# A change to a kernel

A Trainium2 kernel in raw Bass. Each change is traced through the code before it is run; then its result is given, and at the end why.

## The inputs

From the reference program:

~~~python
kernel_name = 'mk_lm_tower_d1_tok_ids4096_r4_ade688'
~~~

The reference program's inputs, by name, type and shape:

~~~text
x: int32 [16, 512]
L0_tok_W: float32 [1024, 4100]
L0_tok_b: float32 [1024]
L0_attn_Win: float32 [128, 1024]
L0_attn_bin: float32 [128]
L0_attn_ln1_w: float32 [4, 128]
L0_attn_ln1_b: float32 [4, 128]
L0_attn_phz_re: float32 [4, 128]
L0_attn_phz_im: float32 [4, 128]
L0_attn_lc_re: float32 [4, 128]
L0_attn_lc_im: float32 [4, 128]
L0_attn_sc_lin: float32 [4, 128]
L0_attn_ln2_w: float32 [4, 128]
L0_attn_ln2_b: float32 [4, 128]
L0_attn_W1: float32 [4, 512, 128]
L0_attn_b1: float32 [4, 512]
L0_attn_W2: float32 [4, 128, 512]
L0_attn_b2: float32 [4, 128]
L0_attn_lnl_w: float32 [128]
L0_attn_lnl_b: float32 [128]
L0_attn_Wout: float32 [1024, 128]
L0_attn_bout: float32 [1024]
L0_ffn_W: float32 [1024, 1024]
L0_ffn_bias: float32 [1024]
L0_ffn_A: float32 [16, 16, 1024]
L0_ffn_Bf: float32 [16, 1024, 16]
L0_ffn_coeffs: float32 [16]
L0_ffn_scales: float32 [16]
~~~

## The kernel

This version passes the check below. Parts that the changes do not touch are left out, as marked.

~~~python
import concourse.bass as bass
from concourse import mybir
from contextlib import ExitStack
P = 128
ABSMAX = bass.bass_isa.ReduceOp.absmax
VOCAB, DIM, DFF, DEPTH = 1024, 128, 512, 4
NSEQ, SEQ = 16, 512
ORDER = 4
EXP = 16 * 16
TILES = NSEQ * SEQ // P
TPS = SEQ // P
STEPS = 2 * TPS
ROUNDS = NSEQ // 2
ROWS = ORDER * (VOCAB + 1)
EPS = 1e-5
ZUP = 256.0
# ... lines 17 to 25 left out
def program(nc, idx, tok_wt, tok_w, cols, tok_b, win, bin_, w1t, w2t, woutt, bout, ffn_wt, ffn_bias,
            lora_a, lora_bt, out, ptab, tok3):
    f32, f16, bf16, i32 = mybir.dt.float32, mybir.dt.float16, mybir.dt.bfloat16, mybir.dt.int32
    u32 = mybir.dt.uint32
    ALU, ACT, AX = mybir.AluOpType, mybir.ActivationFunctionType, mybir.AxisListType
    HV = VOCAB // 2
    VC = VOCAB // P
    FC = DFF // P
    KC = EXP // P
    ctx = ExitStack()
    with ctx:
        def sb(name, shape, dt=f32):
            return ctx.enter_context(nc.sbuf_tensor(name, shape, dt))
        def pb(name, shape, dt=f32):
            return ctx.enter_context(nc.psum_tensor(name, shape, dt))
        def sem(name):
            return ctx.enter_context(nc.semaphore(name))
        ident = sb("ident", [P, P])
        ident16 = sb("ident16", [P, P], f16)
        ones_b = sb("ones_b", [P, P], bf16)
        par = sb("par", [P, PWIDTH])
        idx_sb = sb("idx_sb", [P, TILES, ORDER + 1], i32)
        idx_now = sb("idx_now", [P, ORDER + 1], i32)
        idx_first = sb("idx_first", [P, STEPS, ORDER + 1], i32)
        eps_t = sb("eps_t", [P, TPS])
        mhalf = sb("mhalf", [P, TPS])
        w1h = sb("w1h", [P, DEPTH * DFF], f16)
        w1l = sb("w1l", [P, DEPTH * DFF], f16)
        w2 = sb("w2", [P, DEPTH, FC, DIM])
        woh = sb("woh", [P, VOCAB], f16)
        wol = sb("wol", [P, VOCAB], f16)
        weh = sb("weh", [P, VC, VOCAB], f16)
        wel = sb("wel", [P, VC, VOCAB], f16)
        bias_parts = sb("bias_parts", [P, VOCAB], bf16)
# ... lines 60 to 62 left out
        bo_row = sb("bo_row", [P, VOCAB])
        bin_row = sb("bin_row", [P, DIM])
        sm = sb("sm", [P, 96])
        G = sb("G", [P, STEPS, VOCAB])
        H1 = sb("H1", [P, STEPS, VOCAB])
        pacc = sb("pacc", [P, STEPS, DIM])
        h = [sb("hA", [P, TPS, DIM]), sb("hB", [P, TPS, DIM])]
# ... lines 70 to 72 left out
        fz = sb("fz", [P, SEQ])
        fzh = sb("fzh", [P, SEQ], f16)
        fzl = sb("fzl", [P, SEQ], f16)
        fg = sb("fg", [P, FC, SEQ])
        fy = sb("fy", [P, SEQ])
        lzf = sb("lzf", [P, P])
        lzh = [sb("lzhA", [P, SEQ], f16), sb("lzhB", [P, SEQ], f16)]
        lzl = [sb("lzlA", [P, SEQ], f16), sb("lzlB", [P, SEQ], f16)]
# ... lines 81 to 88 stand in the diff
        mv = {n: sb("mv_" + n, [P, TPS, 2]) for n in "cfle"}
        ve = {n: sb("ve_" + n, [P, TPS]) for n in "cfle"}
        rs = {n: sb("rs_" + n, [P, TPS]) for n in "cfle"}
        st["i"], mv["i"] = sb("st_i", [P, STEPS, 12]), sb("mv_i", [P, STEPS, 2])
        ve["i"], rs["i"] = sb("ve_i", [P, STEPS]), sb("rs_i", [P, STEPS])
        TC = pb("TC", [P, SEQ])
        TF = pb("TF", [P, SEQ])
# ... lines 96 to 102 stand in the diff
        win_sb = conv[:, 4:6, :].rearrange("p a b -> p (a b)")
        tokb_row = w2[:, 0:2, :, :].rearrange("p a b c -> p (a b c)")
        tok3s = [w[:, :, :].rearrange("p a b -> p (a b)").bitcast(f32).rearrange("p (t v) -> p t v", t=4) for w in (weh, wel)]
        winT = ezT[0][:, :, :].rearrange("p a b -> p (a b)").bitcast(f32).rearrange("p (v d) -> p v d", v=VC)
        w1f = G[:, 4:6, :].rearrange("p a b -> p (a b)")
        wof, bfs = G[:, 6, :], G[:, 7, :]
        bh = G[:, 4, 0:HV].bitcast(bf16)
        la = conv[:, 0:4, :].rearrange("p a b -> p (a b)").rearrange("p (k i) -> p k i", k=KC)
# ... lines 111 to 120 left out
        wmaxp = S(70, 3)
        stw, mvw = S(74, 12), S(86, 2)
        t4, = (S(88),)
        def pcol(name, n=0, w=1):
            return par[:, PCOLS[name][0] + n:PCOLS[name][0] + n + w]
        s_par, s_idx, s_rows, s_win, s_w1, s_wo, s_w2, s_weff, s_lora, s_bo = (
            sem(n) for n in ("par_in", "idx_in", "rows_in", "win_in", "w1_in", "wo_in", "w2_in",
                             "ffnw_in", "lora_in", "bout_in"))
        s_wblk = [sem("wblk_in0"), sem("wblk_in1")]
        s_const = sem("consts")
        s_id16 = sem("ident16_done")
        s_idx2 = sem("idx_offset")
        s_dv = sem("dve_setup")
        s_lo_chain = sem("vector_setup_chain")
        s_pl = sem("pool_setup")
        s_rad = sem("radius")
        s_pmag = sem("magnitude")
        s_winc, s_winp, s_winT, s_bpp, s_bp = (sem(n) for n in (
            "win_centred", "win_transposed", "win_t_copied", "bp_product", "bp_done"))
        s_ptp, s_pte, s_ptt, s_ptr = (sem(n) for n in (
            "ptab_product", "ptab_evacuated", "ptab_turned", "ptab_rows"))
        s_ptd = [sem("ptab_out0"), sem("ptab_out1")]
        s_ptl = sem("ptab_out_last")
        s_b1m, s_bom, s_lom = sem("b1_product"), sem("bo_product"), sem("lora_product")
        s_lad, s_max, s_red = sem("lora_added"), sem("wmax_part"), sem("wmax_all")
        s_hi, s_lo = sem("w_hi"), sem("w_lo")
        s_scaled = sem("w_scale")
        s_setup = sem("vector_ready")
        s_t3i, s_t3a, s_t3o = sem("tok3_in"), sem("tok3_added"), sem("tok3_out")
        s_gT, s_gP = sem("g_token_sum"), sem("g_projected_sum")
        s_ix, s_mv = sem("idx_now_ready"), sem("h1_moved")
        i_st, i_mv, i_ve, i_rs, i_h = (sem("in_" + n) for n in ("stats", "meanvar", "vareps", "rstd", "h"))
        c_st, c_mv, c_ve, c_rs, c_z, c_zT, c_x, c_rot, c_scan, c_prod, c_y, c_yT, c_h = (sem("conv_" + n) for n in (
            "stats", "meanvar", "vareps", "rstd", "z", "zT", "x", "rot", "scan", "prod", "y", "yT", "h"))
        f_st, f_mv, f_ve, f_rs, f_z, f_zT, f_zh, f_zl, f_f1, f_g, f_f2, f_y, f_yT, f_h = (sem("ffn_" + n) for n in (
# ... lines 156 to 163 stand in the diff
            if not (isinstance(v, int) and v <= 0):
                eng.wait_ge(s, v)
        def held(eng, v):
            return v if isinstance(v, int) else eng.to_reg(v)
        class Round:
            def __init__(self, p):
                n = p if isinstance(p, int) else 3
                self.p = p
                self.layers = n < ROUNDS
                self.first, self.n = n == 0, n
            def ffn(self, k):
                return 0 <= STEPS * self.n + k - 1 < STEPS * ROUNDS
            def end(self, k):
                return self.n >= 1 and k < STEPS
            def end_mm(self, k):
                return 0 <= STEPS * (self.n - 1) + k - 1 < TILES
            def end_late(self, k):
                return 0 <= STEPS * (self.n - 1) + k - 2 < TILES
            def gather(self, k):
                return STEPS <= STEPS * self.n + 7 + k < TILES
# ... lines 184 to 190 stand in the diff
            body(Round(0))
            body(Round(1))
            with eng.Fori(2, ROUNDS - 1) as p:
                body(Round(p))
            body(Round(ROUNDS - 1))
            body(Round(ROUNDS))
        block = ctx.enter_context(nc.Block())
        @block.sync
        def _(sp):
# ... lines 200 to 207 left out
            t3 = tok_wt[(ORDER - 1) * (VOCAB + 1):(ORDER - 1) * (VOCAB + 1) + VOCAB, :].rearrange("(g t p) v -> g p t v", p=P, t=4)
# ... lines 209 to 237 left out
            def body(r):
                for k in range(r.steps()):
                    if r.end_late(k):
                        tau = STEPS * (r.p - 1) + k - 2
                        sp.wait_ge(e_out, 2 * tau + 2)
                        sp.dma_start(out[bass.ds(tau * P, P), HV:VOCAB], oh[:, :]).then_inc(s_out_b, 16)
                    if r.end_mm(k):
                        tau = STEPS * (r.p - 1) + k - 1
                        sp.wait_ge(e_out, 2 * tau + 1)
                        sp.dma_start(out[bass.ds(tau * P, P), 0:HV], h2[(k - 1) % 2][:, 0:HV]).then_inc(s_out[(k - 1) % 2], 16)
# ... lines 248 to 256 left out
        def _(pool):
            nc.gpsimd.memset(ident[:, :], 0.0).then_inc(s_pl, 1)
# ... lines 259 to 262 left out
            nc.gpsimd.affine_select(out=ident[:, :], in_=ident[:, :], compare_op=ALU.not_equal, fill=1.0, base=0,
# ... lines 264 to 279 left out
            def first_tokens(s):
                for k in range(ORDER):
                    if k == ORDER - 1:
                        pool.wait_ge(s_t3o, 32)
                    after(pool, s_gT, 16 * TPS * (ORDER * s + k))
                    for t in range(TPS * s, TPS * s + TPS):
# ... lines 286 to 290 left out
            for k in range(ORDER):
                last = ((k + 1) * (VOCAB + 1) - 1) // 512
# ... lines 293 to 295 left out
                pool.wait_ge(s_ptd[0], 16 * min(last // 2 + 1, 4))
                pool.wait_ge(s_ptd[1], 16 * min((last + 1) // 2, 4))
                if last == 8:
                    pool.wait_ge(s_ptl, 16)
                after(pool, s_gP, 16 * STEPS * k)
                for t in range(STEPS):
                    if k == ORDER - 1 and t == TPS:
                        pool.wait_ge(s_gP, 16 * (STEPS * k + TPS))
                    gather_proj(t, idx_first[:, t, k:k + 1], k == 0, (k + 1) * (VOCAB + 1))
            def rstd(n, tiles, mvsem, vesem, rssem, v, at=0):
                q = slice(at, at + tiles)
                pool.wait_ge(mvsem, v + 1)
                nc.gpsimd.tensor_tensor(ve[n][:, q], mv[n][:, q, 1], eps_t[:, 0:tiles], ALU.add).then_inc(vesem, 1)
                pool.wait_ge(vesem, v + 1)
                nc.gpsimd.tensor_tensor(rs[n][:, q], ve[n][:, q], mhalf[:, 0:tiles], ALU.pow).then_inc(rssem, 1)
            for t in range(TPS):
                rstd("i", 1, i_mv, i_ve, i_rs, t, t)
            def body(r):
                p = r.p
                for k in range(STEPS):
                    def gather_round(kk):
                        if not r.gather(k):
                            return
                        tau, slot = STEPS * p + 7 + k, (7 + k) % STEPS
                        before = held(pool, 64 * tau + 16 * kk)
# ... lines 321 to 324 left out
                        if kk == 0:
                            nc.gpsimd.tensor_copy(idx_now[:, :], idx_sb[:, bass.ds(tau, 1), :].rearrange("p a b -> p (a b)")).then_inc(s_ix, 1)
                            moved, used = held(pool, tau - STEPS + 1), held(pool, 2 * (p if k else p - 1) + slot // TPS + 1)
                            copied = held(pool, tau - STEPS + 1)
                            pool.wait_ge(s_const, 2)
                            pool.wait_ge(s_ix, copied)
                            pool.wait_ge(s_mv, moved)
                            pool.wait_ge(i_h, used)
                        gather_tok(slot, idx_now[:, :], kk)
                        gather_proj(slot, idx_now[:, kk:kk + 1], kk == 0)
# ... lines 335 to 345 stand in the diff
                        u, L = STEPS * p + k, k // 2
                        pool.wait_ge(c_x, u + 1)
                        after(pool, c_y, u)
                        nc.gpsimd.tensor_tensor(cxc, cx, cosT[:, L, :], ALU.mult).then_inc(c_rot, 1)
                        nc.gpsimd.tensor_tensor(cxs, cx, sinT[:, L, :], ALU.mult).then_inc(c_rot, 1)
                    gather_round(1)
                    if r.end(k):
# ... lines 353 to 362 stand in the diff
            act.wait_ge(s_winp, 1)
            nc.scalar.activation(winT.rearrange("p v d -> p (v d)"), FO[:, :], ACT.Copy).then_inc(s_winT, 1)
            act.wait_ge(s_pmag, 1)
            nc.scalar.activation(rad, mag, ACT.Tanh).then_inc(s_rad, 1)
            def high(dst, src, n):
                nc.scalar.activation(dst, src, ACT.Identity, scale=wsc[:, n:n + 1]).then_inc(s_hi, 1)
            def rows_copied(b):
# ... lines 370 to 373 left out
                if b < 8:
                    nc.scalar.activation(pt_rows[b % 2].rearrange("p t d -> p (t d)"), (TC, TF)[b % 2][:, :], ACT.Copy).then_inc(s_ptr, 1)
                else:
                    nc.scalar.activation(pt_rows[0][0:w, 0, :], TC[0:w, 0:P], ACT.Copy).then_inc(s_ptr, 1)
            act.wait_ge(s_bp, 1)
            for b in range(9):
# ... lines 380 to 383 left out
                nc.scalar.activation(ptT[b % 2][:, 0:n], F1[b % 2][:, 0:n], ACT.Identity, bias=bp4).then_inc(s_pte, 1)
                if b >= 1:
                    rows_copied(b - 1)
                if b == 2:
                    act.wait_ge(s_scaled, 1)
                    for v in range(VC):
# ... lines 390 to 396 left out
            def body(r):
                p = r.p
                for k in range(STEPS):
                    u, uf, tau, L, Lf = STEPS * p + k, STEPS * p + k - 1, STEPS * (p - 1) + k, k // 2, (k - 1) % STEPS // 2
                    if r.layers:
                        act.wait_ge(c_zT, u + 1)
                        after(act, c_yT, u)
                        nc.scalar.activation(cx, TC[:, :], ACT.Silu, bias=pcol("ln1_b", L), scale=pcol("ln1_w", L)).then_inc(c_x, 1)
                    if r.ffn(k):
# ... lines 406 to 436 stand in the diff
            mm = nc.tensor.matmul
            def turn(dst, src, n, idt=None):
                idt = ident if idt is None else idt
                for t in range(n):
                    last = nc.tensor.transpose(dst[:, P * t:P * t + P], src[:, P * t:P * t + P], idt[:, :])
                return last
            pe.wait_ge(s_const, 2)
            pe.wait_ge(s_winc, 1)
            turn(FO, win_sb, VC).then_inc(s_winp, 1)
            pe.wait_ge(s_winT, 1)
            pe.wait_ge(s_par, 16)
            for v in range(VC):
                last = mm(TC[:, 0:1], winT[:, v, :], pcol("tok_b", v), start=v == 0, stop=v == VC - 1)
            last.then_inc(s_bpp, 1)
            pe.wait_ge(s_bp, 1)
            pe.wait_ge(s_lad, 1)
            pe.wait_ge(s_lora, 32)
            for v in range(VC):
                for n in range(2):
# ... lines 456 to 458 left out
                    for q in range(KC):
                        last = mm(F1[n][:, :], la[:, q, P * v:P * v + P], lb[:, q, n * HV:n * HV + HV],
                                  start=q == 0, stop=q == KC - 1)
                    last.then_inc(s_lom, 1)
            pe.wait_ge(s_w1, 16)
            for L in range(DEPTH):
                for c in range(FC):
                    n = FC * L + c
                    last = mm(FO[:, n:n + 1], w1f[:, P * n:P * n + P], pcol("ln2_b", L), start=True, stop=True)
            last.then_inc(s_b1m, 1)
            pe.wait_ge(s_wo, 16)
            pe.wait_ge(s_dv, 3)
            for n in range(2):
                last = mm(FW[:, n * HV:n * HV + HV], lnlb, wof[:, n * HV:n * HV + HV], start=True, stop=True)
            last.then_inc(s_bom, 1)
            def turn_block(b):
# ... lines 475 to 477 left out
                dst = (TC, TF)[b % 2]
                if b < 8:
                    turn(dst, ptT[b % 2], 4).then_inc(s_ptt, 1)
                else:
                    w = ROWS - 8 * 512
                    nc.tensor.transpose(dst[0:w, 0:P], ptT[b % 2][:, 0:w], ident[:, :]).then_inc(s_ptt, 1)
            pe.wait_ge(s_lad, 2 * VC + 1)
            for b in range(9):
# ... lines 486 to 488 left out
                for half in range(2):
                    pe.wait_ge(s_wblk[half], 16 * (b + 1))
                    for v in range(4):
                        last = mm(F1[b % 2][:, 0:n], winT[:, 4 * half + v, :], wblk[half][:, v, 0:n],
                                  start=half == 0 and v == 0, stop=half == 1 and v == 3)
                    last.then_inc(s_ptp, 1)
# ... lines 495 to 500 left out
            def split3(dst, wh, wl, ah, al, start, stop):
                mm(dst, wh, ah, start=start, stop=False)
                mm(dst, wl, ah, start=False, stop=False)
                return mm(dst, wh, al, start=False, stop=stop)
            def body(r):
                p = r.p
                for k in range(STEPS + 1 if r.n == ROUNDS else STEPS):
                    u, uf, tau, Lf = STEPS * p + k, STEPS * p + k - 1, STEPS * (p - 1) + k, (k - 1) % STEPS // 2
# ... lines 509 to 536 stand in the diff
                        for v in range(VC):
                            zT = ezT[(k - 1) % 2]
                            zh, zl = zT[:, 0, P * v:P * v + P], zT[:, 1, P * v:P * v + P]
                            mm(FO[:, o], zh, weh[:, v, o], start=False, stop=False)
# ... lines 541 to 557 stand in the diff
                        up(1)
# ... lines 559 to 583 stand in the diff
            V = nc.vector
            done = [0]
            def chain(ins):
                done[0] += 1
                ins.then_inc(s_lo_chain, 1)
                dve.wait_ge(s_lo_chain, done[0])
            dve.wait_ge(s_par, 16)
            chain(V.tensor_tensor(t1, pcol("phz_re", 0, 4), pcol("phz_re", 0, 4), ALU.mult))
# ... lines 592 to 594 left out
            chain(V.bn_stats(stw[:, 0:6], win_sb[:, 0:HV]))
            chain(V.bn_stats(stw[:, 6:12], win_sb[:, HV:VOCAB]))
            chain(V.bn_aggr(mvw, stw))
            V.tensor_scalar(win_sb, win_sb, mvw[:, 0:1], None, ALU.subtract).then_inc(s_winc, 1)
            chain(V.tensor_tensor(lw, pcol("coeffs", 0, 2), pcol("scales", 0, 2), ALU.mult))
            dve.wait_ge(s_lora, 32)
            chain(V.tensor_scalar(lb[:, 0, :], lb[:, 0, :], lw[:, 0:1], None, ALU.mult))
            V.tensor_scalar(lb[:, 1, :], lb[:, 1, :], lw[:, 1:2], None, ALU.mult).then_inc(s_lad, 1)
            dve.wait_ge(s_idx, 16)
            for k in range(ORDER):
                V.tensor_scalar(idx_sb[:, :, k], idx_sb[:, :, k], float(k * (VOCAB + 1)), None, ALU.add).then_inc(s_idx2, 1)
            dve.wait_ge(s_const, 2)
            V.tensor_copy(ident16[:, :], ident[:, :]).then_inc(s_id16, 1)
            V.tensor_copy(lnlb, pcol("lnl_b").to_broadcast([P, P])).then_inc(s_dv, 2)
            dve.wait_ge(s_bpp, 1)
            V.tensor_scalar(bp4, TC[:, 0:1], 0.25, None, ALU.mult).then_inc(s_bp, 1)
            dve.wait_ge(s_rows, 32)
            for n in range(2):
                dve.wait_ge(s_t3i, 32)
                bb = tokb_row.rearrange("p (o v) -> p o v", o=1).to_broadcast([P, 4, VOCAB])
                V.tensor_tensor(tok3s[n], tok3s[n], bb, ALU.add).then_inc(s_t3a, 1)
            dve.wait_ge(s_weff, 16)
            for v in range(VC):
                for n in range(2):
                    c = 2 * v + n
                    dve.wait_ge(s_lom, c + 1)
                    o = weff[:, v, n * HV:n * HV + HV]
                    V.tensor_tensor(o, o, F1[n][:, :], ALU.add).then_inc(s_lad, 1)
            dve.wait_ge(s_lad, 2 * VC + 1)
# ... lines 624 to 631 left out
            chain(V.tensor_tensor(bo_row[:, :], bo_row[:, :], FW[:, :], ALU.add))
            chain(V.tensor_scalar(wof, wof, pcol("lnl_w"), None, ALU.mult))
            V.tensor_reduce(wmaxp[:, 2:3], wof, AX.X, ALU.max, apply_absolute_value=True).then_inc(s_max, 1)
            def scale(n):
                dve.wait_ge(s_red, n + 1)
                chain(V.tensor_scalar(wmax[:, n:n + 1], wmax[:, n:n + 1], 1e-30, None, ALU.max))
                chain(V.tensor_scalar(wds[:, n:n + 1], wmax[:, n:n + 1], 1.0 / (WUP * ZUP), None, ALU.mult))
# ... lines 639 to 641 left out
            for n in range(3):
                scale(n)
            for v in range(VC):
                dve.wait_ge(s_hi, 1 + v)
                chain(V.scalar_tensor_tensor(out=wel[:, v, :], in0=weff[:, v, :], scalar=wsc[:, 0:1], in1=weh[:, v, :],
                                             op0=ALU.mult, op1=ALU.subtract))
            dve.wait_ge(s_hi, VC + 1)
            chain(V.scalar_tensor_tensor(out=w1l[:, :], in0=w1f, scalar=wsc[:, 1:2], in1=w1h[:, :], op0=ALU.mult, op1=ALU.subtract))
            dve.wait_ge(s_hi, VC + 2)
            chain(V.scalar_tensor_tensor(out=wol[:, :], in0=wof, scalar=wsc[:, 2:3], in1=woh[:, :], op0=ALU.mult, op1=ALU.subtract))
            chain(V.tensor_scalar(bfs, bfs, wsc[:, 0:1], ZUP, ALU.mult, ALU.mult))
            for q in range(3):
                chain(V.tensor_copy(bh, bfs))
                if q == 0:
                    chain(V.tensor_scalar(bias_parts[:, :], bh, ident[:, 0:1], None, ALU.mult))
                else:
                    chain(V.scalar_tensor_tensor(out=bias_parts[:, :], in0=bh, scalar=ident[:, q:q + 1], in1=bias_parts[:, :],
                                                 op0=ALU.mult, op1=ALU.add))
                if q < 2:
                    chain(V.tensor_tensor(bfs, bfs, bh, ALU.subtract))
# ... lines 662 to 677 left out
            chain(V.tensor_tensor(u0r, t1, t2, ALU.subtract))
# ... lines 679 to 685 left out
            while m < SEQ:
# ... lines 687 to 691 left out
                chain(V.tensor_tensor(cosT[:, :, m:2 * m], tmp[0][:, :, 0:m], tmp[1][:, :, 0:m], ALU.subtract))
# ... lines 693 to 698 left out
                chain(V.tensor_tensor(cs1, t1, t2, ALU.subtract))
# ... lines 700 to 708 left out
            def norm_stats(n, src, tiles, width, s_stat, s_mean, v):
                parts = max(1, width // 512)
                for t in range(tiles):
                    for q in range(parts):
                        w = width // parts
                        last = V.bn_stats(st[n][:, t, 6 * q:6 * q + 6], src(t)[:, q * w:q * w + w])
                last.then_inc(s_stat, 1)
                done_v = held(dve, v + 1)
                dve.wait_ge(s_const, 2)
                dve.wait_ge(s_stat, done_v)
                for t in range(tiles):
                    last = V.bn_aggr(mv[n][:, t, :], st[n][:, t, 0:6 * parts])
                last.then_inc(s_mean, 1)
            def normalise(n, dst, hs):
                for t in range(TPS):
                    last = V.tensor_scalar(dst[:, P * t:P * t + P], hs[:, t, :], mv[n][:, t, 0:1], rs[n][:, t:t + 1],
                                           ALU.subtract, ALU.mult)
                return last
            def tile_stats(slot, tau):
                whole = STEPS * ORDER * 16
                dve.wait_ge(s_gT, whole // 2 if isinstance(tau, int) and tau < TPS else
                            whole if isinstance(tau, int) and tau < STEPS else 64 * tau + 64)
                for q in range(2):
                    last = V.bn_stats(st["i"][:, slot, 6 * q:6 * q + 6], G[:, slot, q * HV:q * HV + HV])
                last.then_inc(i_st, 1)
                done_v = held(dve, tau + 1)
# ... lines 735 to 737 left out
            for t in range(TPS):
                tile_stats(t, t)
            for b in range(2):
                dve.wait_ge(s_ptd[b], 64)
            dve.wait_ge(s_ptl, 16)
            def body(r):
                p = r.p
                for k in range(r.steps()):
                    u, uf, tau, L, Lf = STEPS * p + k, STEPS * p + k - 1, STEPS * (p - 1) + k, k // 2, (k - 1) % STEPS // 2
# ... lines 747 to 757 stand in the diff
                        dve.wait_ge(i_rs, TPS * v + TPS)
                        after(dve, l_z, v - 1)
                        for t in range(TPS):
                            slot = TPS * k + t
                            last = V.scalar_tensor_tensor(out=hc[:, t, :], in0=pacc[:, slot, :], scalar=rs["i"][:, slot:slot + 1],
                                                          in1=bin_row[:, :], op0=ALU.mult, op1=ALU.add)
                        last.then_inc(i_h, 1)
                    if layers:
                        if k < 2:
                            dve.wait_ge(i_h, 2 * p + k + 1)
# ... lines 768 to 790 stand in the diff
                        after(dve, s_out_b, 16 * te)
                        V.scalar_tensor_tensor(out=oh[:, :], in0=FO[:, HV:VOCAB], scalar=wds[:, 0:1], in1=h2[k % 2][:, HV:VOCAB],
                                               op0=ALU.mult, op1=ALU.add).then_inc(e_out, 1)
                    if end:
                        dve.wait_ge(e_wo, tau + 1)
                        if not (r.n == 1 and k < 2):
                            dve.wait_ge(s_out[k % 2], 16 * ((STEPS // 2) * (p - 1) + k // 2))
                            dve.wait_ge(e_out, 2 * tau - 2)
                        dve.wait_ge(s_mv, tau + 1)
                        V.scalar_tensor_tensor(out=h2[k % 2], in0=FW[:, :], scalar=wds[:, 2:3], in1=H1[:, k, :],
                                               op0=ALU.mult, op1=ALU.add).then_inc(e_h2, 1)
                        dve.wait_ge(e_h2, tau + 1)
                        norm_stats("e", lambda t: h2[k % 2], 1, VOCAB, e_st, e_mv, tau)
                    if ffn:
                        dve.wait_ge(f_zh, uf + 1)
# ... lines 806 to 811 stand in the diff
                        rb = rad[:, L:L + 1].to_broadcast([P, SEQ])
                        for n, (src, dst, u0) in enumerate(((cxc, cur, u0r), (cxs, cui, u0i))):
                            dve.wait_ge(c_rot, 2 * u + n + 1)
# ... lines 815 to 821 stand in the diff
                            dve.wait_ge(c_scan, 2 * u + n + 1)
                            V.scalar_tensor_tensor(out=dst, in0=src, scalar=pcol("sc_lin", L), in1=tab[:, L, :],
                                                   op0=ALU.mult, op1=ALU.mult).then_inc(c_prod, 1)
                        dve.wait_ge(c_prod, 2 * u + 2)
# ... lines 826 to 839 stand in the diff
                        V.tensor_tensor(flat(hc), flat(hc), TC[:, :], ALU.add).then_inc(c_h, 1)
# ... lines 841 to 852 stand in the diff
           L0_attn_b1, L0_attn_W2, L0_attn_b2, L0_attn_lnl_w, L0_attn_lnl_b, L0_attn_Wout, L0_attn_bout, L0_ffn_W,
           L0_ffn_bias, L0_ffn_A, L0_ffn_Bf, L0_ffn_coeffs, L0_ffn_scales):
    import numpy as np
    import concourse.bacc as bacc
    from concourse.bass_utils import run_bass_kernel_spmd
    a = lambda v: np.asarray(v)
    c = np.ascontiguousarray
    xs = a(x)
    ctxs = np.stack([np.pad(xs, ((0, 0), (s, 0)), constant_values=VOCAB)[:, :SEQ] for s in (3, 2, 1, 0, 0)], -1)
# ... lines 862 to 874 left out
    arrays = {
# ... lines 876 to 878 left out
        "w2t": c(a(L0_attn_W2).transpose(0, 2, 1).reshape(DEPTH, DFF // P, P, DIM).transpose(2, 0, 1, 3)),
        "woutt": c(a(L0_attn_Wout).T), "bout": c(a(L0_attn_bout)), "ffn_wt": chunks(a(L0_ffn_W).T), "ffn_bias": c(a(L0_ffn_bias)),
        "lora_a": chunks(a(L0_ffn_A).reshape(EXP, VOCAB)),
        "lora_bt": chunks(c(a(L0_ffn_Bf).transpose(0, 2, 1)).reshape(EXP, VOCAB)),
# ... lines 883 to 885 left out
    out = nc.dram_tensor("out", (NSEQ * SEQ, VOCAB), mybir.dt.float32, kind="ExternalOutput").ap()
    ptab = nc.dram_tensor("ptab", (ROWS, DIM), mybir.dt.float32, kind="Internal").ap()
    tok3 = nc.dram_tensor("tok3", (VOCAB, VOCAB), mybir.dt.float32, kind="Internal").ap()
    program(nc, *args, out, ptab, tok3)
    r = run_bass_kernel_spmd(nc, [arrays], core_ids=[0])
    return r.results[0]["out"].reshape(NSEQ, SEQ, VOCAB)
~~~

## The check

Each version is built for the chip and then run in the instruction-level simulator with its race detector on. The run must end, and the outputs must be finite and agree with the reference within bounds. A version can fail by a data race, a semaphore race, a deadlock, NaN or inf, wrong values, a read of memory that it has not written, or a refusal by the build. The simulator fills memory that was never written with NaN and refuses most reads of bytes that still belong to an earlier tile.

## Change 1, to the kernel above

~~~diff
--- before.py
+++ after.py
@@ -81,8 +81,6 @@
         AR = sb("AR", [P, 4 * VOCAB])
         h2 = [AR[:, 0:VOCAB], AR[:, VOCAB:2 * VOCAB]]
         ez = AR[:, 2 * VOCAB:3 * VOCAB]
-        ezh = AR[:, 3 * VOCAB:3 * VOCAB + HV].bitcast(f16)
-        ezl = AR[:, 3 * VOCAB + HV:4 * VOCAB].bitcast(f16)
         ezT = [sb("ezT0", [P, 2, VOCAB], f16), sb("ezT1", [P, 2, VOCAB], f16)]
         oh = sb("oh", [P, HV])
         st = {n: sb("st_" + n, [P, TPS, 12]) for n in "cfle"}
@@ -96,7 +94,6 @@
         F1 = [pb("F1a", [P, SEQ]), pb("F1b", [P, SEQ])]
         FO = pb("FO", [P, VOCAB])
         FW = pb("FW", [P, VOCAB])
-        FT = [FW[:, n * HV:n * HV + HV].bitcast(f16) for n in range(2)]
         wblk = [AR[:, 2048 * n:2048 * n + 2048].rearrange("p (v j) -> p v j", v=4) for n in range(2)]
         ptT = [fg[:, n, :] for n in range(2)]
         pt_rows = [fz[:, :].rearrange("p (t d) -> p t d", t=4), fy[:, :].rearrange("p (t d) -> p t d", t=4)]
@@ -156,8 +153,8 @@
             "stats", "meanvar", "vareps", "rstd", "z", "zT", "zh", "zl", "f1", "g", "f2", "y", "yT", "h"))
         l_st, l_mv, l_ve, l_rs, l_z, l_zT, l_zh, l_zl = (sem("last_" + n) for n in (
             "stats", "meanvar", "vareps", "rstd", "z", "zT", "zh", "zl"))
-        e_wo, e_h2, e_st, e_mv, e_ve, e_rs, e_z, e_zh, e_zl, e_T, e_zT, e_mm, e_out = (sem("end_" + n) for n in (
-            "wo", "h2", "stats", "meanvar", "vareps", "rstd", "z", "zh", "zl", "turned", "zT", "mm", "out"))
+        e_wo, e_h2, e_st, e_mv, e_ve, e_rs, e_z, e_zh, e_zl, e_T, e_mm, e_out = (sem("end_" + n) for n in (
+            "wo", "h2", "stats", "meanvar", "vareps", "rstd", "z", "zh", "zl", "turned", "mm", "out"))
         s_out = [sem("out_dma0"), sem("out_dma1")]
         s_out_b = sem("out_dma_second_half")
         def after(eng, s, v):
@@ -184,7 +181,7 @@
             def stats(self, k):
                 return STEPS <= STEPS * self.n + 6 + k < TILES
             def last(self, k):
-                return k == 7 and self.layers or k == 0 and self.n >= 1
+                return k < 2 and self.n >= 1
             def steps(self):
                 return STEPS + 2 if self.n == ROUNDS else STEPS
         def rounds(eng, body):
@@ -335,11 +332,15 @@
                     if r.first and k == 1:
                         for t in range(TPS, STEPS):
                             rstd("i", 1, i_mv, i_ve, i_rs, t, t)
-                    if r.stats(k) and k < 2:
+                    if r.last(k):
+                        rstd("l", TPS, l_mv, l_ve, l_rs, 2 * (p - 1) + k)
+                    if r.stats(k) and k == 1:
                         rstd("i", 1, i_mv, i_ve, i_rs, STEPS * p + 6 + k, (6 + k) % STEPS)
+                    if r.last(k) and r.ffn(k):
+                        rstd("f", TPS, f_mv, f_ve, f_rs, STEPS * p + k - 1)
                     if r.layers:
                         rstd("c", TPS, c_mv, c_ve, c_rs, STEPS * p + k)
-                    if r.ffn(k):
+                    if r.ffn(k) and not r.last(k):
                         rstd("f", TPS, f_mv, f_ve, f_rs, STEPS * p + k - 1)
                     gather_round(0)
                     if r.layers:
@@ -353,10 +354,8 @@
                         rstd("e", 1, e_mv, e_ve, e_rs, STEPS * (p - 1) + k)
                     gather_round(2)
                     gather_round(3)
-                    if r.stats(k) and k >= 2:
+                    if r.stats(k) and k != 1:
                         rstd("i", 1, i_mv, i_ve, i_rs, STEPS * p + 6 + k, (6 + k) % STEPS)
-                    if r.last(k):
-                        rstd("l", TPS, l_mv, l_ve, l_rs, 2 * p - (k == 0))
             rounds(pool, body)
         @block.scalar
         def _(act):
@@ -406,31 +405,27 @@
                         act.wait_ge(f_zT, uf + 1)
                         after(act, f_f1, 4 * uf)
                         nc.scalar.activation(fzh[:, :], TF[:, :], ACT.Copy, scale=ZUP).then_inc(f_zh, 1)
+                    if r.last(k):
+                        act.wait_ge(l_zT, 2 * (p - 1) + k + 1)
+                        if r.n >= 2:
+                            act.wait_ge(e_wo, STEPS * (p - 2) + TPS * (k + 1))
+                        nc.scalar.activation(lzh[k][:, :], TC[:, :], ACT.Copy, scale=ZUP).then_inc(l_zh, 1)
+                    if r.ffn(k):
                         for c in range(FC):
                             act.wait_ge(f_f1, 4 * uf + c + 1)
                             after(act, f_f2, uf)
                             nc.scalar.activation(fg[:, c, :], F1[c % 2][:, :], ACT.Silu, bias=b1p[:, FC * Lf + c:FC * Lf + c + 1],
                                                  scale=wds[:, 1:2]).then_inc(f_g, 1)
                     if r.end(k):
-                        act.wait_ge(e_z, tau + 1)
-                        after(act, e_T, 2 * tau)
-                        nc.scalar.activation(ezh, ez, ACT.Copy, scale=ZUP).then_inc(e_zh, 1)
+                        act.wait_ge(e_T, tau + 1)
+                        after(act, e_mm, 2 * tau - 2)
+                        nc.scalar.activation(ezT[k % 2][:, 0, :], FW[:, :], ACT.Copy, scale=ZUP).then_inc(e_zh, 1)
                     if r.ffn(k):
                         act.wait_ge(f_f2, uf + 1)
                         after(act, f_yT, uf)
-                        if k < 2:
-                            after(act, l_zT, 2 * (p - 1) + k + 1)
+                        if r.last(k):
+                            act.wait_ge(l_zT, 2 * (p - 1) + k + 1)
                         nc.scalar.activation(fy[:, :], TF[:, :], ACT.Identity, bias=pcol("b2", Lf)).then_inc(f_y, 1)
-                    if r.end(k):
-                        for n in range(2):
-                            act.wait_ge(e_T, 2 * tau + n + 1)
-                            after(act, e_mm, 2 * tau - 2)
-                            nc.scalar.activation(ezT[k % 2][:, n, :], FT[n], ACT.Copy).then_inc(e_zT, 1)
-                    if r.last(k):
-                        v, s = (2 * p, 0) if k == 7 else (2 * p - 1, 1)
-                        act.wait_ge(l_zT, v + 1)
-                        after(act, e_wo, STEPS * ((p if k == 7 else p - 1) - 1) + TPS * (s + 1))
-                        nc.scalar.activation(lzh[s][:, :], F1[0][:, :], ACT.Copy, scale=ZUP).then_inc(l_zh, 1)
             rounds(act, body)
         @block.tensor
         def _(pe):
@@ -509,28 +504,37 @@
                     def project():
                         s, t = k // TPS, k % TPS
                         pe.wait_ge(l_zl, 2 * (p - 1) + s + 1)
-                        after(pe, e_zT, 2 * tau)
+                        after(pe, e_zh, tau)
+                        after(pe, e_zl, tau)
                         for n in range(2):
                             o = slice(n * HV, n * HV + HV)
                             mm(FW[:, o], lzh[s][:, P * t:P * t + P], woh[:, o], start=True, stop=False)
                             mm(FW[:, o], lzh[s][:, P * t:P * t + P], wol[:, o], start=False, stop=False)
                             last = mm(FW[:, o], lzl[s][:, P * t:P * t + P], woh[:, o], start=False, stop=True)
                         last.then_inc(e_wo, 1)
-                    if r.end(k) and k > 0:
-                        project()
-                    if r.layers:
+                    def z_conv():
                         pe.wait_ge(c_z, u + 1)
                         after(pe, c_h, u)
                         turn(TC, cz, TPS).then_inc(c_zT, 1)
-                    if r.ffn(k):
+                    def z_ffn():
                         pe.wait_ge(f_z, uf + 1)
                         after(pe, f_h, uf)
                         turn(TF, fz, TPS).then_inc(f_zT, 1)
-                    if r.end(k) and k == 0:
-                        project()
+                    def z_last():
+                        v = 2 * (p - 1) + k
+                        pe.wait_ge(l_z, v + 1)
+                        if r.layers:
+                            pe.wait_ge(c_x, u + 1)
+                        elif k == 1:
+                            pe.wait_ge(l_zl, v)
+                        else:
+                            pe.wait_ge(c_h, u)
+                        turn(TC, fy, TPS).then_inc(l_zT, 1)
                     def end_half(n):
                         tp = tau - 1
-                        pe.wait_ge(e_zT, 2 * tp + 2)
+                        if n == 0:
+                            pe.wait_ge(e_zh, tp + 1)
+                            pe.wait_ge(e_zl, tp + 1)
                         after(pe, e_out, 2 * tp - 1 + n)
                         o = slice(n * HV, n * HV + HV)
                         mm(FO[:, o], ones_b[:, :], bias_parts[:, o], start=True, stop=False)
@@ -541,17 +545,30 @@
                             mm(FO[:, o], zh, wel[:, v, o], start=False, stop=False)
                             last = mm(FO[:, o], zl, weh[:, v, o], start=False, stop=v == VC - 1)
                         last.then_inc(e_mm, 1)
-                    if r.end_mm(k):
-                        end_half(0)
                     def up(c):
                         after(pe, f_g, 4 * uf + c - 1)
-                        if k < 2 and c == 0:
-                            after(pe, l_zl, 2 * (p - 1) + k + 1)
                         w = slice(DFF * Lf + P * c, DFF * Lf + P * c + P)
                         split3(F1[c % 2][:, :], w1h[:, w], w1l[:, w], fzh[:, :], fzl[:, :], True, True).then_inc(f_f1, 1)
                     def down(c):
                         pe.wait_ge(f_g, 4 * uf + c + 1)
                         return mm(TF[:, :], w2[:, Lf, c, :], fg[:, c, :], start=c == 0, stop=c == FC - 1)
+                    if r.end(k) and k > 0:
+                        project()
+                    if r.last(k):
+                        if r.end_mm(k):
+                            end_half(0)
+                        if r.ffn(k):
+                            z_ffn()
+                        if r.layers:
+                            z_conv()
+                        z_last()
+                    else:
+                        if r.layers:
+                            z_conv()
+                        if r.ffn(k):
+                            z_ffn()
+                        if r.end_mm(k):
+                            end_half(0)
                     if r.ffn(k):
                         pe.wait_ge(f_zl, uf + 1)
                         up(0)
@@ -559,25 +576,24 @@
                         up(2)
                         down(0)
                         up(3)
+                        if r.end(k) and k == 0:
+                            project()
                         down(1)
                         down(2)
                         down(3).then_inc(f_f2, 1)
                     if r.layers:
                         pe.wait_ge(c_y, u + 1)
+                        if r.last(k):
+                            pe.wait_ge(l_zl, 2 * (p - 1) + k + 1)
                         turn(TC, cy, TPS).then_inc(c_yT, 1)
                     if r.end(k):
-                        pe.wait_ge(e_zh, tau + 1)
-                        turn(FT[0], ezh, VC, ident16).then_inc(e_T, 1)
-                        pe.wait_ge(e_zl, tau + 1)
-                        turn(FT[1], ezl, VC, ident16).then_inc(e_T, 1)
+                        pe.wait_ge(e_z, tau + 1)
+                        turn(FW, ez, VC).then_inc(e_T, 1)
                     if r.ffn(k):
                         pe.wait_ge(f_y, uf + 1)
                         turn(TF, fy, TPS).then_inc(f_yT, 1)
                     if r.end_mm(k):
                         end_half(1)
-                    if r.last(k):
-                        pe.wait_ge(l_z, 2 * p - (k == 0) + 1)
-                        turn(F1[0], fy, TPS).then_inc(l_zT, 1)
             rounds(pe, body)
         @block.vector
         def _(dve):
@@ -747,11 +763,24 @@
                     layers, ffn, end = r.layers, r.ffn(k), r.end(k)
                     hc, hf = h[k % 2], h[(k - 1) % 2]
                     flat = lambda a: a[:, :, :].rearrange("p t d -> p (t d)")
+                    if r.last(k):
+                        v = 2 * (p - 1) + k
+                        dve.wait_ge(f_h, u - 1)
+                        norm_stats("l", lambda t: hc[:, t, :], TPS, DIM, l_st, l_mv, v)
                     if r.first and k == 1:
                         for t in range(TPS, STEPS):
                             tile_stats(t, t)
-                    if r.stats(k) and k < 2:
+                    if r.stats(k) and k == 1:
                         tile_stats((6 + k) % STEPS, STEPS * p + 6 + k)
+                    def stats_ffn():
+                        dve.wait_ge(c_h, uf + 1)
+                        norm_stats("f", lambda t: hf[:, t, :], TPS, DIM, f_st, f_mv, uf)
+                    if ffn and r.last(k):
+                        stats_ffn()
+                    if r.last(k):
+                        dve.wait_ge(l_rs, v + 1)
+                        after(dve, f_yT, uf)
+                        normalise("l", fy, hc).then_inc(l_z, 1)
                     if layers and k < 2:
                         v = 2 * p + k
                         dve.wait_ge(s_gP, (16 * 28 if k == 0 else 512) if r.first else 64 * (TPS * v + TPS))
@@ -768,23 +797,22 @@
                         else:
                             dve.wait_ge(f_h, u - 1)
                         norm_stats("c", lambda t: hc[:, t, :], TPS, DIM, c_st, c_mv, u)
-                    if ffn:
-                        dve.wait_ge(c_h, uf + 1)
-                        norm_stats("f", lambda t: hf[:, t, :], TPS, DIM, f_st, f_mv, uf)
-                    if layers:
+                    if ffn and not r.last(k):
+                        stats_ffn()
+                    def z_conv():
                         dve.wait_ge(c_rs, u + 1)
                         after(dve, c_zT, u)
                         normalise("c", cz, hc).then_inc(c_z, 1)
-                    if ffn:
+                    def z_ffn():
                         dve.wait_ge(f_rs, uf + 1)
                         after(dve, f_zT, uf)
                         normalise("f", fz, hf).then_inc(f_z, 1)
-                    if r.last((k - 1) % STEPS) if k else r.n >= 1:
-                        v, s = (2 * p - 2, 0) if k == 0 else (2 * p - 1, 1)
-                        if k < 2:
-                            dve.wait_ge(l_zh, v + 1)
-                            V.scalar_tensor_tensor(out=lzl[s][:, :], in0=F1[0][:, :], scalar=ZUP, in1=lzh[s][:, :],
-                                                   op0=ALU.mult, op1=ALU.subtract).then_inc(l_zl, 1)
+                    if layers and not r.last(k):
+                        z_conv()
+                    if ffn:
+                        z_ffn()
+                    if layers and r.last(k):
+                        z_conv()
                     if r.end_late(k):
                         te = tau - 2
                         dve.wait_ge(e_mm, 2 * te + 2)
@@ -806,6 +834,11 @@
                         after(dve, f_f1, 4 * uf)
                         V.scalar_tensor_tensor(out=fzl[:, :], in0=TF[:, :], scalar=ZUP, in1=fzh[:, :],
                                                op0=ALU.mult, op1=ALU.subtract).then_inc(f_zl, 1)
+                    low_halves = lambda: V.scalar_tensor_tensor(out=lzl[k][:, :], in0=TC[:, :], scalar=ZUP, in1=lzh[k][:, :],
+                                                                op0=ALU.mult, op1=ALU.subtract).then_inc(l_zl, 1)
+                    if r.last(k):
+                        dve.wait_ge(l_zh, 2 * (p - 1) + k + 1)
+                        low_halves()
                     if layers:
                         V.tensor_tensor(H1[:, k, :], G[:, k, :], bo_row[:, :], ALU.add).then_inc(s_mv, 1)
                     if layers:
@@ -815,7 +848,7 @@
                             V.tensor_tensor_scan(dst, rb, src, u0[:, L:L + 1], ALU.mult, ALU.add).then_inc(c_scan, 1)
                     if end:
                         dve.wait_ge(e_rs, tau + 1)
-                        after(dve, e_zl, tau)
+                        after(dve, e_T, tau)
                         V.tensor_scalar(ez, h2[k % 2], mv["e"][:, 0, 0:1], rs["e"][:, 0:1], ALU.subtract, ALU.mult).then_inc(e_z, 1)
                     if layers:
                         for n, (src, dst, tab) in enumerate(((cur, cxc, cosT), (cui, cxs, sinT))):
@@ -826,14 +859,14 @@
                         V.tensor_tensor(cy, cxc, cxs, ALU.add).then_inc(c_y, 1)
                     if end:
                         dve.wait_ge(e_zh, tau + 1)
-                        after(dve, e_T, 2 * tau)
-                        V.scalar_tensor_tensor(out=ezl, in0=ez, scalar=ZUP, in1=ezh, op0=ALU.mult, op1=ALU.subtract).then_inc(e_zl, 1)
+                        V.scalar_tensor_tensor(out=ezT[k % 2][:, 1, :], in0=FW[:, :], scalar=ZUP, in1=ezT[k % 2][:, 0, :],
+                                               op0=ALU.mult, op1=ALU.subtract).then_inc(e_zl, 1)
                     if r.end_mm(k):
                         tp = tau - 1
                         dve.wait_ge(e_mm, 2 * tp + 1)
                         hb = h2[(k - 1) % 2][:, 0:HV]
                         V.scalar_tensor_tensor(out=hb, in0=FO[:, 0:HV], scalar=wds[:, 0:1], in1=hb, op0=ALU.mult, op1=ALU.add).then_inc(e_out, 1)
-                    if r.stats(k) and k >= 2:
+                    if r.stats(k) and k != 1:
                         tile_stats((6 + k) % STEPS, STEPS * p + 6 + k)
                     if layers:
                         dve.wait_ge(c_yT, u + 1)
@@ -841,12 +874,6 @@
                     if ffn:
                         dve.wait_ge(f_yT, uf + 1)
                         V.tensor_tensor(flat(hf), flat(hf), TF[:, :], ALU.add).then_inc(f_h, 1)
-                    if r.last(k):
-                        v, s = (2 * p, 0) if k == 7 else (2 * p - 1, 1)
-                        dve.wait_ge(f_h, uf + 1)
-                        norm_stats("l", lambda t: h[s][:, t, :], TPS, DIM, l_st, l_mv, v)
-                        dve.wait_ge(l_rs, v + 1)
-                        normalise("l", fy, h[s]).then_inc(l_z, 1)
             rounds(dve, body)
 def kernel(x, L0_tok_W, L0_tok_b, L0_attn_Win, L0_attn_bin, L0_attn_ln1_w, L0_attn_ln1_b, L0_attn_phz_re,
            L0_attn_phz_im, L0_attn_lc_re, L0_attn_lc_im, L0_attn_sc_lin, L0_attn_ln2_w, L0_attn_ln2_b, L0_attn_W1,
~~~

### Trace

1. Hunks, in order.
   - Buffers: `ezh`, `ezl` and the f16 alias `FT` of `FW` go.
   - Semaphores: `e_zT` goes.
   - `last(k)`: from k == 7 or k == 0 to `k < 2 and self.n >= 1`.
   - Pool: `rstd("l")` moves to the head of the step, `rstd("f")` goes before `rstd("c")` on last steps, and the k = 0 `rstd("i")` becomes late.
   - ACT: `lzh[k]` is now read from `TC` rather than `F1[0]`; `ezT[k % 2][:, 0, :]` is read from `FW`.
   - PE: `project`, `z_conv`, `z_ffn`, `z_last` and `end_half` are reordered. At k = 0 `project()` moves between `up(3)` and `down(1)`. `z_last` turns `fy` into `TC`, and `ez` is turned in fp32 into `FW`.
   - DVE: `l` statistics and normalise move to the head of the step, `low_halves` goes after `fzl`, and the low part of `ezT` is read from `FW`.

2. Indices of `last`. With n = 1, k = 0: u = 8, uf = 7, v = 0. The statistics wait `dve.wait_ge(f_h, u - 1)` needs 7, which is units 0 to 6; unit 6 is the last layer of `h[0]`. With k = 1, f_h needs 8, met by unit 7 at the end of k = 0. A middle round p = 4, k = 1 gives u = 33, f_h 32, v = 7. At n = 8, k = 1: u = 65, f_h 64, v = 15. All counts are reachable, and all are DVE's own earlier increments.

3. Does the new order of Pool match DVE's at a last step? At p = 1, k = 0 DVE issues the `l` statistics, then `stats_ffn()`, then waits `l_rs` 1. Pool does `l`, then `f`, then `c`. Its `l` needs only `l_mv`. At k = 1 DVE issues `tile_stats` before `stats_ffn`, and Pool has `i` between `l` and `f`. The wait `i_rs` of 8p + 8 at k = 1 covers tile 8p + 7, issued just before; tile 8p + 6 came late in k = 0. No circle here.

4. Is `hc` overwritten too early by `i_h`? The `l` normalise reads it first on the same in-order engine, and `after(dve, l_z, v - 1)` with v = 2p + k asks for 2p + k - 1, exactly the count that normalise reaches. `fy` is free under `after(dve, f_yT, uf)`, and ACT's later write of `fy` waits `l_zT`. That closes both buffers.

5. `TC` carries three transposes at a last step. `z_conv` waits `c_h` u. `z_last` waits `c_x` u + 1, ACT's read. `turn(TC, cy, TPS)` waits `l_zl` 2(p - 1) + k + 1, and DVE's low half runs after `l_zh`, so both readers are finished. At n = 8, k = 0 the wait is `c_h` 64, and at k = 1 it is `l_zl` 15. Bank use is ordered.

6. `FW` carries the projection and then the turned `ez`. `project` waits `e_zh` and `e_zl` at tau. The turn waits `e_z` tau + 1, which follows DVE's read of `FW` for `h2`. ACT waits `e_T`, and DVE waits `e_zh`. `ezT[k % 2]` is protected by `after(act, e_mm, 2 * tau - 2)`. The fp32 `ez` goes to fp32 `FW` with the default `ident`; operands are legal. DVE's low-half instruction has one PSUM input, as the Trainium skill's PSUM page requires.

7. Now the moved `project()` at k = 0. First trip: n = 1, p = 1, tau = 0. PE's order is `end_half(0)` (skipped, since tau - 1 = -1), `z_ffn`, `z_conv`, `z_last`, then:
   - `pe.wait_ge(f_zl, uf + 1)`, that is 8;
   - `up(0)` through `up(3)`;
   - `project()`, which waits `pe.wait_ge(l_zl, 2 * (p - 1) + s + 1)`, that is 1, and then increments `e_wo` to 1.

   Who supplies f_zl = 8 and l_zl = 1? Both are on DVE.

8. DVE's order in the same step, after `z_ffn()` and `z_conv()`: `end_late(0)` is false (tau - 2 = -2). Then comes
   `if end: dve.wait_ge(e_wo, tau + 1)`,
   with `end = r.end(k)`; `end(0)` is `self.n >= 1 and k < STEPS`, true. So DVE waits for e_wo ≥ 1. After that in the text come the `h2` write, `norm_stats("e", ...)`, `if ffn: dve.wait_ge(f_zh, uf + 1)`, the `fzl` write with `.then_inc(f_zl, 1)`, and only then `low_halves()` with `.then_inc(l_zl, 1)`.

9. Can DVE's wait be met otherwise? `e_wo` is incremented only by `last.then_inc(e_wo, 1)` in `project`. At n = 0 `end` is false, so the count is 0 on entry. The only call at k = 0 is the one after `up(3)`; `if r.end(k) and k > 0: project()` belongs to later steps, behind this one on PE.
   PE stands at f_zl ≥ 8. Seven increments exist, from units 0 to 6, and the eighth lies behind DVE's e_wo wait. So PE waits for DVE and DVE waits for PE. Even with `f_zl` supplied, `project` would stop on `l_zl` 1, whose `low_halves` is behind the same wait.

10. Is an order between the hunks hidden? The printed unchanged lines run `if end:` ... `norm_stats("e", ...)`, `if ffn:`, `dve.wait_ge(f_zh, uf + 1)`, and the hunk headed -806 continues with `after(dve, f_f1, 4 * uf)` and `fzl`. The hunk at 768 ends at offset +28 and that at 806 begins at +28, so nothing moved between them. Before the change, k = 0's `project()` stood ahead of the `f_zl` wait and its `lzl` was written ahead of the `e_wo` wait; the reordering dropped both facts. Separate engine queues do not help: the Trainium skill's architecture page says each engine has its own instruction stream and meets others only by semaphores, so each stream stops at its unmet wait.

11. Could anything else fail first? The whole of round n = 0 takes the non-last branches, which keep the c-then-f order on Pool, PE and DVE. The accesses of n = 1, k = 0 before the stop were ordered in steps 3 to 5. ACT gets through `fzh` and `lzh[0]` and then waits on `f_f1`, which never grows further.

12. Forecast: a cycle between PE and DVE at round 1, step 0, on every schedule: `e_wo` ≥ 1 is awaited by DVE ahead of `fzl` and `low_halves`, and both of those are awaited by PE ahead of the `e_wo` increment. No race or illegal operand turned up that would be met earlier. The run should stop as a deadlock.

Verdict before the run: it deadlocks (chance of passing: 3 in 100).

### Result

The version deadlocked.

~~~text
DeadlockException: Deadlock detected!
simulate(): machine quiescent with 7 timeline(s) still parked — deadlock:
  Core 0: PE waits for DVE, DVE waits for PE.
  The program has branches, so an instruction said to be still to come may never run.
  Core 0: PE is stuck at I-4097 (EventSemaphore, just before kernel.py:497): ffn_zl (Sem174) is 7 and must be >= 8. DVE I-8824 (TensorScalarPtr, kernel.py:835) would add 1, but comes 7 instructions after I-8814, where DVE is stuck; 24 more instructions would add to it.
  Core 0: DVE is stuck at I-8814 (EventSemaphore, just before kernel.py:828): end_wo (Sem189) is 0 and must be >= 1. PE I-4121 (Matmult, kernel.py:513) would add 1, but comes 19 instructions after I-4097, where PE is stuck; 31 more instructions would add to it.
  Core 0: ACT is stuck at I-2691 (EventSemaphore, just before kernel.py:417): ffn_f1 (Sem175) is 28 and must be >= 29. PE I-4100 (Matmult, kernel.py:499) would add 1, but comes 3 instructions after I-4097, where PE is stuck; 99 more instructions would add to it.
  Core 0: SP is stuck at I-124 (DMACopy, kernel.py:244): end_out (Sem200) is 0 and must be >= 1. DVE I-8947 (TensorScalarPtr, kernel.py:868) would add 1, but comes 92 instructions after I-8814, where DVE is stuck; 63 more instructions would add to it.
  Core 0: PL is stuck at I-1123 (TensorTensor, kernel.py:305): end_meanvar (Sem192) is 0 and must be >= 1. DVE I-8821 (BNStatsAggregate, kernel.py:736) would add 1, but comes 5 instructions after I-8814, where DVE is stuck; 31 more instructions would add to it.
~~~

## Trying a fix

Steps 7 to 9 found this fault. `ffn_zl` 7 of 8 is PE's wait ahead of `up(0)`; `end_wo` 0 of 1 is DVE's. A repair must put both `fzl` and `low_halves()` ahead of DVE's `e_wo` wait at k = 0, keeping the moved `project()`.

~~~diff
--- before.py
+++ after.py
@@ -820,5 +820,5 @@
                         V.scalar_tensor_tensor(out=oh[:, :], in0=FO[:, HV:VOCAB], scalar=wds[:, 0:1], in1=h2[k % 2][:, HV:VOCAB],
                                                op0=ALU.mult, op1=ALU.add).then_inc(e_out, 1)
-                    if end:
+                    def end_stats():
                         dve.wait_ge(e_wo, tau + 1)
                         if not (r.n == 1 and k < 2):
@@ -830,4 +830,6 @@
                         dve.wait_ge(e_h2, tau + 1)
                         norm_stats("e", lambda t: h2[k % 2], 1, VOCAB, e_st, e_mv, tau)
+                    if end and k > 0:
+                        end_stats()
                     if ffn:
                         dve.wait_ge(f_zh, uf + 1)
@@ -840,4 +842,6 @@
                         dve.wait_ge(l_zh, 2 * (p - 1) + k + 1)
                         low_halves()
+                    if end and k == 0:
+                        end_stats()
                     if layers:
                         V.tensor_tensor(H1[:, k, :], G[:, k, :], bo_row[:, :], ALU.add).then_inc(s_mv, 1)
~~~

At k = 0 DVE now supplies `f_zl` and `l_zl` before it waits for `e_wo`, so PE reaches `project()`. The block still precedes the write of `H1[:, k, :]`, whose old value `h2` needs. Pool's `rstd("e")` needs `e_mv`, which DVE issues before awaiting `e_rs`. Later steps keep their order, with `project()` at PE's head. The remaining risk is a second fault in round 1 or later that the deadlock hid, perhaps at a left-out line. Chance of passing: 86 in 100.

The patched version passed the check.

The run confirms that, with `end_stats()` behind `fzl` and `low_halves()` at k = 0, all rounds complete in the simulator; the patched version was not run on a chip. The patch cures the fault and keeps the moved `project()`. It gives up no usable order: with `project()` moved behind the `f_zl` wait, the `h2` write could not come before `fzl` on that step. Calling both low-half writes ahead of the `if end:` block on every step would also break this cycle, but that version was not run. The change's other hunks were not tested alone.

## Why change 1 failed

The deciding rule is that an increment standing behind an unmet wait in its own engine's queue cannot satisfy another engine. It comes from the code's waits, and the Trainium skill's architecture page gives each engine its own instruction stream that meets others only through semaphores. Before the change, both the place of `project()` and that of the `lzl` write kept the cycle open. A chip would hang too (not run).

The trace in hindsight. Steps 7 to 9 decided it, and they hold. Step 11 is right that ACT waits on `f_f1`. Step 10 inferred from hunk offsets that nothing moved between the printed `if end:` block and the `fzl` write; the message's instruction order, with I-8824 seven after I-8814, confirms it. The failing run does not test the later steps that were called ordered; the patched version covers these in simulation only.

To carry over. When a producer such as `project()` is moved later on one engine's queue, list the waits it now stands behind and check that no other engine's source for those waits sits after its own wait on that producer, directly or through a further engine, starting with the first trip where the count is zero.
